# A change to a kernel

A Trainium2 kernel in raw Bass. Each change is traced through the code before it is run; then its result is given, and at the end why.

## The inputs

The reference program's inputs, by name, type and shape:

~~~text
L0_attn_hidden_states: float32 [2, 512, 256]
L0_attn_Wq: float32 [256, 2048]
L0_attn_Wk: float32 [256, 2048]
L0_attn_Wv: float32 [256, 2048]
L0_attn_Wo: float32 [2048, 256]
L0_attn_bo: float32 [256]
L0_ffn_router_w: float32 [256, 8]
L0_ffn_gate_w: float32 [8, 256, 256]
L0_ffn_up_w: float32 [8, 256, 256]
L0_ffn_down_w: float32 [8, 256, 256]
L0_ffn_shared_gate_w: float32 [256, 256]
L0_ffn_shared_up_w: float32 [256, 256]
L0_ffn_shared_down_w: float32 [256, 256]
L1_attn_Wqkv: float32 [256, 384]
L1_attn_bqkv: float32 [384]
L1_attn_Wo: float32 [256, 256]
L1_attn_bo: float32 [256]
L1_ffn_router_w: float32 [256, 8]
L1_ffn_gate_w: float32 [8, 256, 256]
L1_ffn_up_w: float32 [8, 256, 256]
L1_ffn_down_w: float32 [8, 256, 256]
L1_ffn_shared_gate_w: float32 [256, 256]
L1_ffn_shared_up_w: float32 [256, 256]
L1_ffn_shared_down_w: float32 [256, 256]
~~~

## The kernel

This version passes the check below. Parts that the changes do not touch are left out, as marked.

~~~python
from contextlib import ExitStack
import concourse.bass as bass
from concourse import mybir
F32 = mybir.dt.float32
F32R = mybir.dt.float32r
BF16 = mybir.dt.bfloat16
I32 = mybir.dt.int32
U32 = mybir.dt.uint32
ALU = mybir.AluOpType
ACT = mybir.ActivationFunctionType
AX = mybir.AxisListType
P = 128
B, S, D = 2, 512, 256
NT = B * S // P
TB = S // P
KC = D // P
# ... lines 17 to 21 left out
CH = SL // P
# ... lines 23 to 25 left out
NR = NT + E - 1
NSF = 7
NXG = 8
NU = NT + NR
def routed(u):
    return u - NSF if NSF <= u < NSF + NR else None
def shared_tile(u):
    return u if u < NSF else u - NR
NQ, NKV, HD = 32, 8, 8
# ... lines 35 to 42 stand in the diff
def build(nc, a, out):
    ctx = ExitStack()
    with ctx:
        def sem(name):
            return ctx.enter_context(nc.semaphore(name))
        def at(name, shape, dt, where):
            n = 1
            for d in shape[1:]:
                n *= d
            size = n * (2 if dt == BF16 else 4)
            t = nc.alloc_sbuf_tensor_at(name, shape, dt, offset=where[0])
            where[0] += (size + 31) // 32 * 32
            assert where[0] <= LIMIT, (name, where[0], LIMIT, here[0])
            return t
# ... lines 57 to 63 left out
        xn = xn_id[:, :, 0:D]
        in_xT = [here[0]]
        xT = at("xT", [P, KC, B * S], F32, here)
        in_y, l1_in_y = [here[0]], [here[0]]
        y = at("y", [P, NT, D], F32, here)
        ident = at("ident", [P, P], F32, here)
        identb = at("identb", [P, P], BF16, here)
        ones = at("ones", [P, P], F32, here)
# ... lines 72 to 89 left out
        zeros = at("zeros", [P, D], F32, here)
# ... lines 91 to 118 left out
        me = [here[0]]
        w_gu = at("w_gu", [P, E, KC, 2 * F], F32, me)
        in_wd = me[0]
# ... lines 122 to 136 left out
        cnt = at("cnt", [P, E], F32, me)
        cmp = at("cmp", [P, E, E], F32, me)
        tiles_of = at("tiles_of", [P, E], F32, me)
        tiles_end = at("tiles_end", [P, E], F32, me)
        row0 = at("row0", [P, E], F32, me)
        place = at("place", [P, NT, E], F32, me)
        slot_f = at("slot_f", [P, NT], F32, me)
        slot = at("slot", [P, NT], U32, me)
        past = at("past", [P, 16, E], F32, me)
# ... lines 146 to 175 stand in the diff
        routed_y = [nc.dram_tensor(f"routed_y{l}", [NR + B * S, D], F32).ap() for l in range(2)]
        x_loaded = sem("x_loaded")
        small_loaded = sem("small_loaded")
        consts = sem("consts")
        const_casts = sem("const_casts")
        zeroed = sem("zeroed")
        var_ready, rstd_ready = ([sem(f"{n}_{of}") for of in "xy"] for n in ("var_ready", "rstd_ready"))
        dve_chain = sem("dve_chain")
        xn_ready, xT_made, xT_ready = sem("xn_ready"), sem("xT_made"), sem("xT_ready")
        numbered = sem("numbered")
        x_summed = sem("x_summed")
        last_summed = sem("last_summed")
        stored = sem("stored")
        w_loaded = {n: sem(f"w_loaded_{n}") for n in ("k", "q", "v", "o")}
        w_hi_ready, w_lo_ready = ({n: sem(f"w_{p}_{n}") for n in "kq"} for p in ("hi", "lo"))
        split_hi, split_lo, xT_lo_ready = sem("split_hi"), sem("split_lo"), sem("xT_lo_ready")
        product = sem("product")
# ... lines 193 to 197 left out
        out_done = sem("out_done")
        y_ready = sem("y_ready")
        pool_chain = sem("pool_chain")
        def per_layer(name):
            return [sem(f"{name}{l}") for l in range(2)]
# ... lines 203 to 205 left out
        rank_read, logits_read = per_layer("rank_read"), per_layer("logits_read")
        slot_ready, expert_ready = per_layer("slot_ready"), per_layer("expert_ready")
        best_ready, score_ready, scaled = per_layer("best_ready"), per_layer("score_ready"), per_layer("scaled")
        scattered = per_layer("scattered")
        xg_loaded = [[sem(f"xg_loaded{l}_{i}") for i in range(NXG)] for l in range(2)]
        xgT_made, xgT_ready = per_layer("xgT_made"), per_layer("xgT_ready")
        gu_made, silu_ready, h_ready = per_layer("gu_made"), per_layer("silu_ready"), per_layer("h_ready")
        hT_made, hT_ready = per_layer("hT_made"), per_layer("hT_ready")
        d_made, yr_ready = per_layer("d_made"), per_layer("yr_ready")
# ... lines 215 to 224 stand in the diff
        av_done, oT_ready, att_ready = sem("av_done"), sem("oT_ready"), sem("att_ready")
        attT_made, proj_made = sem("attT_made"), sem("proj_made")
        att0_copied, att1_copied = sem("att0_copied"), sem("att1_copied")
# ... lines 228 to 258 left out
        def load(eng, dst, src, s):
            return eng.dma_start(dst, src).then_inc(s, 16)
        def sync_program(sp):
# ... lines 262 to 264 left out
            cols = {n: a[f"L0_attn_W{n}"].rearrange("(c p) n -> p c n", p=P) for n in "kqv"}
            rows = a["L0_attn_Wo"].rearrange("(j p) n -> p j n", p=P)
# ... lines 267 to 312 left out
        def sp_moe(sp, l):
# ... lines 314 to 316 left out
            for e in range(E):
                for i, n in enumerate(("gate", "up")):
                    load(sp, w_gu[:, e, :, i * F:(i + 1) * F], a[f"{pre}{n}_w"][e].rearrange("(c p) f -> p c f", p=P),
                         moe_w[l])
                load(sp, w_d[:, e], a[f"{pre}down_w"][e].rearrange("(c p) f -> p c f", p=P), moe_w[l])
            sp.wait_ge(scattered[l], 16 * NT)
            def fetch(r):
                if r >= NXG:
                    sp.wait_ge(yr_stored[l][(r - NXG) % 4], 16 * ((r - NXG) // 4 + 1))
                load(sp, xg[r % NXG][:], sorted_x[l][r * P:(r + 1) * P, :], xg_loaded[l][r % NXG])
# ... lines 327 to 334 stand in the diff
            rows = routed_y[l][NR:, :].rearrange("(t p) d -> p t d", p=P)
            for t in range(0, NT, 2):
                load(sp, y[:, t:t + 2, :], rows[:, t:t + 2, :], gathered[l][t // 2])
        N_CONSTS = 14
        def gpsimd_program(pool):
            g = nc.gpsimd
            count = [0]
            def link(ins):
                count[0] += 1
                ins.then_inc(pool_chain, 1)
                pool.wait_ge(pool_chain, count[0])
            def weight_lo(n, s):
                full, hi, lo = {"k": (wk_f, wk_hi, wk_lo), "q": (wq_f, wq_hi, wq_lo)}[n]
# ... lines 348 to 350 left out
                g.tensor_tensor(lo[:], full[:], hi[:].bitcast(F32), ALU.subtract).then_inc(w_lo_ready[n], 1)
# ... lines 352 to 365 left out
            for t in range(TB):
                ins = g.affine_select(out=pick[:], in_=pick[:], compare_op=ALU.not_equal, fill=1.0, base=-32 * t,
# ... lines 368 to 393 left out
        def pool_rstd(pool, of, p, half):
            sl = slice(half * TB, (half + 1) * TB)
# ... lines 396 to 399 left out
            pool.wait_ge(rstd_ready[of], 2 * n + 1)
            nc.gpsimd.tensor_tensor(shift[of][:, sl], nmean[of][:, sl], rstd[of][:, sl],
                                    ALU.mult).then_inc(rstd_ready[of], 1)
# ... lines 403 to 416 stand in the diff
                sl = slice(half * TB, (half + 1) * TB)
                pool.wait_ge(split_hi, half + 1)
                g.tensor_tensor(xn_lo[:, sl], xn[:, sl], xn_hi[:, sl].bitcast(F32), ALU.subtract).then_inc(split_lo, 1)
            pool.wait_ge(split_lo, 2)
            for b in range(B):
                for zero in (nk[b], rec_hi[b], rec_lo[b]):
                    g.memset(zero[:].bitcast(F32), 0.0).then_inc(rec_zeroed, 1)
            for s in range(NS):
                for b in range(B):
                    pool.wait_ge(dve_done, dve_through(s, ("K", b, TB - 1)))
                    hi, lo = k_hi[b][:].bitcast(F32), k_lo[b][:].bitcast(F32)
                    if s or b:
                        pool.wait_ge(product, made(s, ("S", 0, 0)) if b else made(s - 1, ("S", 1, 0)))
# ... lines 430 to 440 left out
        def pool_moe(pool, l):
# ... lines 442 to 451 left out
            if l == 0:
                pool_l1(pool)
            for r in range(NR):
# ... lines 455 to 460 stand in the diff
            def link(ins):
                count[0] += 1
                ins.then_inc(dve_chain, 1)
                dve.wait_ge(dve_chain, count[0])
            def mark(ins):
                count[0] += 1
                ins.then_inc(dve_chain, 1)
            def settle():
                dve.wait_ge(dve_chain, count[0])
            dve.wait_ge(consts, 4)
            v.tensor_copy(identb[:], ident[:]).then_inc(const_casts, 1)
# ... lines 472 to 474 left out
            def stats(src, half, make=None, y_before=0):
                of = int(src is y)
                tiles = range(half * TB, (half + 1) * TB)
# ... lines 478 to 492 left out
            def close_x(p, half):
# ... lines 494 to 496 left out
                for t in range(half * TB, (half + 1) * TB):
                    ins = v.scalar_tensor_tensor(x[:, t, :], y[:, t, :], rstd[1][:, t:t + 1], x[:, t, :],
# ... lines 499 to 515 left out
            def turn_lo(i):
                dve.wait_ge(xT_ready, i + 1)
                cols = slice(i * 256, (i + 1) * 256)
# ... lines 519 to 539 left out
        def dve_l0(dve, link, mark, settle):
# ... lines 541 to 544 left out
            for s, n in BY_DVE:
                kind, b, i = n
# ... lines 547 to 580 left out
                elif kind == "KVO":
                    ins = v.tensor_tensor(kvo_lo[b][:, 2 * i:2 * i + 2], pt[:].rearrange("p (j m) -> p j m", j=2),
                                          kvo_hi[b][:, 2 * i:2 * i + 2].bitcast(F32), ALU.subtract)
                else:
                    ins = v.tensor_tensor(q[b][:, i], q[b][:, i], pt[:], ALU.mult)
# ... lines 586 to 591 left out
        def dve_moe(dve, link, l):
# ... lines 593 to 631 left out
            for i in range(NU + 2):
# ... lines 633 to 637 left out
                if i >= 2:
# ... lines 639 to 643 left out
                    dst = y_shared[:, shared_tile(u), :] if r is None else yr[r % 4][:]
# ... lines 645 to 651 left out
        def scalar_program(act):
            def turn(p, i):
                act.wait_ge(xT_made, 4 * p + i + 1)
                cols = slice(i * 256, (i + 1) * 256)
                dst = xT_hi if p == 0 else xT
                nc.scalar.activation(dst[:, :, cols], ps[i if p else 4 + i][:].rearrange("p (c n) -> p c n", c=KC),
                                     ACT.Copy).then_inc(xT_ready, 1)
            def weight_hi(n, s):
                full, hi = {"k": (wk_f, wk_hi), "q": (wq_f, wq_hi)}[n]
# ... lines 661 to 664 left out
                nc.scalar.activation(hi[:], full[:], ACT.Copy).then_inc(w_hi_ready[n], 1)
            def normalise(p):
                for half in range(2):
                    if p == 0 and half == 1:
                        weight_hi("k", 0)
                    act.wait_ge(rstd_ready[0], 2 * (2 * p + half + 1))
# ... lines 671 to 678 stand in the diff
                        act.wait_ge(last_summed, t + 1)
                        act.wait_ge(rstd_ready[1], 2 * (2 * p + t // TB + 1))
                    nc.scalar.activation(x[:, t, :], x[:, t, :], ACT.Identity,
                                         bias=shift[1][:, t:t + 1]).then_inc(x_summed, 1)
            normalise(0)
            weight_hi("q", 0)
            for s, n in PRODUCTS:
                kind, b, i = n
                pt = bank(s, n)
                if (s, n) in BY_ACT:
                    act.wait_ge(product, made(s, n))
                    if kind == "K":
                        if s:
                            act.wait_ge(ksum_ready, (s - 1) * B + b + 1)
                        nc.scalar.activation(k_hi[b][:, i], pt[:], ACT.Relu).then_inc(act_done, 1)
                    elif kind == "G":
                        nc.scalar.activation(kx[:, i], pt[:], ACT.Copy).then_inc(act_done, 1)
                    elif kind == "Q":
                        if s:
                            act.wait_ge(q_lo_ready, ((s - 1) * B + b) * CH + i + 1)
                        nc.scalar.activation(q[b][:, i], pt[:], ACT.Relu).then_inc(act_done, 1)
                    else:
                        nc.scalar.activation(kvo_hi[b][:, 2 * i:2 * i + 2],
                                             pt[:].rearrange("p (j m) -> p j m", j=2), ACT.Copy).then_inc(act_done, 1)
                elif kind == "BC":
                    act.wait_ge(dve_done, dve_through(s, n))
                    nc.scalar.activation(q_hi[b][:, i], q[b][:, i], ACT.Copy).then_inc(q_hi_ready, 1)
                if s + 1 < NS and n == ("K", 1, TB - 1):
                    weight_hi("k", s + 1)
                if s + 1 < NS and n == ("Q", 1, CH - 1):
# ... lines 709 to 729 stand in the diff
            nc.scalar.activation(score[:], best[:], ACT.Sigmoid).then_inc(score_ready[l], 1)
            for i in range(-2, NU + 1):
                if 0 <= i < NU:
                    act.wait_ge(gu_made[l], i + 1)
                    if i >= 2:
                        act.wait_ge(h_ready[l], i - 1)
                    nc.scalar.activation(sg[i % 2][:], ps[2 + i % 2][:, 0:F], ACT.Silu).then_inc(silu_ready[l], 1)
                if 1 <= i:
# ... lines 738 to 741 left out
                    nc.scalar.activation(hT[u % 2][:], ps[4 + u % 2][:, 0:F].rearrange("p (c n) -> p c n", c=FC),
                                         ACT.Copy).then_inc(hT_ready[l], 1)
                r = i + 2 - NSF
                if 0 <= r < NR:
                    act.wait_ge(xgT_made[l], r + 1)
                    if r >= 2:
                        act.wait_ge(gu_made[l], i + 1)
                    nc.scalar.activation(xgT[r % 2][:], ps[r % 2][:, 0:D].rearrange("p (c n) -> p c n", c=KC),
# ... lines 750 to 759 stand in the diff
                            last = nc.tensor.transpose(ps[i if p else 4 + i][:, c * 256 + t % 2 * P:c * 256 + (t % 2 + 1) * P],
                                                       xn[:, t, c * P:(c + 1) * P], ident[:])
                    last.then_inc(xT_made, 1)
# ... lines 763 to 772 stand in the diff
            def out_mm(s, b, t, j):
                o = acc[b][t // 2][:, t % 2 * D:(t % 2 + 1) * D]
                tok = slice(t * P, (t + 1) * P)
                return split_mm(o, (q_hi[b][:, j, tok], q_lo[b][:, j, tok]), (kvo_hi[b][:, j], kvo_lo[b][:, j]),
                                start=(s == 0 and j == 0 and t % 2 == 0), stop=(s == NS - 1 and j == CH - 1),
                                skip_group_check=True)
            for s, n in STREAM:
                kind, b, i = n
                if kind == "OUT":
                    if i % 2 == 0:
                        pe.wait_ge(dve_done, dve_through(s, ("KVO", b, i // 2)))
                    pe.wait_ge(q_lo_ready, (s * B + b) * CH + i + 1)
# ... lines 785 to 832 left out
                elif kind == "N":
                    pe.wait_ge(dve_done, dve_through(s, ("S", b, 0)))
                    pe.wait_ge(act_done, act_through(s, ("Q", b, CH - 1)))
                    for j in range(CH):
                        for t in range(TB):
                            last = mm(pt[t * 32:(t + 1) * 32, 0:P], nk[b][:, j * 32:(j + 1) * 32],
                                      q[b][:, j, t * P:(t + 1) * P], start=(j == 0), stop=(j == CH - 1),
                                      skip_group_check=True)
# ... lines 841 to 850 left out
        def pe_moe(pe, l):
            mm = nc.tensor.matmul
# ... lines 853 to 922 left out
            for i in range(NU + 2):
# ... lines 924 to 927 left out
                if 1 <= i <= NU:
# ... lines 929 to 933 left out
                    experts[r] = pe.value_load(expert[0:1, r:r + 1], min_val=0, max_val=E - 1)
                    turn_rows(r)
# ... lines 936 to 1001 stand in the diff
                            if what[0] != "o":
                                copy_turn(what)
                    if 0 <= d < STEPS:
                        act.wait_ge(s2_made, d * GH + j + 1)
                        nc.scalar.activation(pr[d % 3][:, j], ps[4 + j % 2], ACT.Exp, scale=SCALE).then_inc(exp_ready, 1)
            for t in range(TB, NT):
# ... lines 1008 to 1147 stand in the diff
                    pe.wait_ge(max_read, 2 * STEPS)
                    if t >= 2:
                        pe.wait_ge(att0_copied, t - 1)
                    into = ps[t % 2]
                else:
                    pe.wait_ge(att_ready, NG)
                    into = ps[t]
                for c in range(KC):
                    last = nc.tensor.transpose(into[:, c * P:(c + 1) * P], xn[:, t, c * P:(c + 1) * P], ident[:])
                last.then_inc(attT_made, 1)
            def project(t):
# ... lines 1159 to 1162 left out
                else:
                    pe.wait_ge(att1_copied, t - TB + 1)
                for c in range(KC):
# ... lines 1166 to 1188 stand in the diff
                    project(c - PROJ_AT - 1)
            for t in range(TB, NT):
                turn_att(t)
            for t in range(TB, NT):
# ... lines 1193 to 1232 stand in the diff
                if t == 0 and n >= 2:
                    dve.wait_ge(max_ready, n - 1)
# ... lines 1235 to 1252 stand in the diff
            def copy_att(t):
                dve.wait_ge(attT_made, t + 1)
# ... lines 1255 to 1270 stand in the diff
                    l1_y(c - PROJ_AT - 1)
                if c == PROJ_AT + TB:
                    close_y(2, 0, lambda t: None)
# ... lines 1274 to 1276 left out
        def _(eng):
            sync_program(eng)
        @block.gpsimd
        def _(eng):
            gpsimd_program(eng)
        @block.vector
        def _(eng):
            vector_program(eng)
        @block.scalar
        def _(eng):
            scalar_program(eng)
        @block.tensor
        def _(eng):
# ... lines 1290 to 1309 left out
~~~

## The check

Each version is built for the chip and then run in the instruction-level simulator with its race detector on. The run must end, and the outputs must be finite and agree with the reference within bounds. A version can fail by a data race, a semaphore race, a deadlock, NaN or inf, wrong values, a read of memory that it has not written, or a refusal by the build. The simulator fills memory that was never written with NaN and refuses most reads of bytes that still belong to an earlier tile. The race detector takes semaphore waits and drains, with what follows from them, as order. Queue order serves between TensorE's matmuls and transposes, except in the row-tile case below; on another engine it does not order a compute instruction's write after an earlier compute instruction's read, whatever the distance. It also counts as data races, when nothing orders them, two engines on one PSUM bank and 32-partition quadrant, reads included; two matmuls from different row tiles of one tiling mode into one bank and quadrant; and two Pool instructions in which different Q7 cores both read or both write the same 16 partitions, the cores being counted from each operand's start partition. A wait on an engine's compute instruction covers its earlier compute instructions. Most reads of SBUF or PSUM bytes last written under another tensor's name are refused, padding included.

## Change 1, to the kernel above

~~~diff
--- before.py
+++ after.py
@@ -35,8 +35,10 @@
 GH = NQ // NKV
 QKV = HD * (NQ + 2 * NKV)
 KEND = HD * (NQ + NKV)
-HW = 64
-MAXAT = 6 * HD
+HW = 32
+NKT = B * NKV // GH
+Q_AT, K_AT, LO_AT = (0, 1), (0, 2), (2, 1)
+MAXAT, MAXN = 3 * HD, 3
 VW = 32
 NG = B * NKV
 SCALE = float(1.0 / HD ** 0.5)
@@ -146,30 +148,24 @@
         expert_f = at("expert_f", [P, 16], F32, me)
         expert = at("expert", [P, 16], I32, me)
         l1 = [here[0]]
-        l1_first = [l1[0]]
-        rest0 = [at(f"rest0_{i}", [P, TB, KEND], F32, l1) for i in range(2)]
-        ks0 = at("ks0", [P, TB, NKV, 2, P], BF16, l1)
-        assert l1[0] <= in_wd
-        pr = [at(f"pr{i}", [P, GH, S], F32, l1_first) for i in range(3)]
-        l1[0] = max(l1[0], l1_first[0])
+        pr = [at(f"pr{i}", [P, GH, S], F32, l1) for i in range(3)]
         qkv = at("qkv", [P, NT, QKV], F32, l1)
-        part = [[at(f"part{b}_{i}", [P, TB, KEND], BF16, l1) for i in range(3)] for b in range(B)]
         oT = at("oT", [P, S], F32, l1)
-        kT = [at(f"kT{b}", [P, NKV, 2, S], BF16, l1) for b in range(B)]
-        assert l1[0] >= me[0]
-        qs = [at(f"qs{b}", [P, TB, NQ, HW], BF16, l1) for b in range(B)]
-        ks1 = at("ks1", [P, TB, NKV, 2, P], BF16, l1)
+        kT = [at(f"kT{n}", [P, S], F32R, l1) for n in range(NKT)]
+        l1[0] = max(l1[0], me[0])
+        qs = [at(f"qs{b}", [P, TB, NQ, HW], F32, l1) for b in range(B)]
+        ks = [at(f"ks{b}", [P, TB, NKV, HW], F32, l1) for b in range(B)]
         vals = at("vals", [P, NT, NKV, VW], F32, l1)
-        bqkv = at("bqkv", [P, QKV], F32, l1)
+        bqkv, bqkv_in = (at(n, [P, QKV], F32, l1) for n in ("bqkv", "bqkv_in"))
+        wqkv_in = at("wqkv_in", [P, KC, QKV], F32, l1)
         wqkv = at("wqkv", [P, KC, QKV], F32, l1)
         wo1 = at("wo1", [P, KC, D], F32, l1)
-        rest1 = [at(f"rest1_{i}", [P, TB, KEND], F32, l1) for i in range(2)]
         mx = [at(f"mx{i}", [P, TB, GH], F32, l1) for i in range(2)]
         mr = [at(f"mr{i}", [P, TB, GH], F32, l1) for i in range(2)]
+        mp = at("mp", [P, MAXN, TB * GH], BF16, l1)
         dn = at("dn", [P, TB, GH], F32, l1)
-        rest, ks = [rest0, rest1], [ks0, ks1]
-        qT1 = [at(f"qT1_{i}", [P, 2, S], BF16, l1_in_y) for i in range(2)]
-        qT2 = [at(f"qT2_{i}", [P, 2, S], BF16, l1_in_y) for i in range(2)]
+        qT1 = [at(f"qT1_{i}", [P, S], F32R, l1_in_y) for i in range(2)]
+        qT2 = [at(f"qT2_{i}", [P, S], F32R, l1_in_y) for i in range(2)]
         psum = ctx.enter_context(nc.psum_tensor("psum", [P, 8 * 512], F32))
         ps = [psum[:, i * 512:(i + 1) * 512] for i in range(8)]
         sorted_x = [nc.dram_tensor(f"sorted_x{l}", [NR * P, D + 1], F32).ap() for l in range(2)]
@@ -215,10 +211,10 @@
         yr_stored = [[sem(f"yr_stored{l}_{i}") for i in range(4)] for l in range(2)]
         gathered = [[sem(f"gathered{l}_{t}") for t in range(0, NT, 2)] for l in range(2)]
         qkv_made, qkv_ready, turn_copied = (sem(n) for n in ("qkv_made", "qkv_ready", "turn_copied"))
-        q_stacked, k_stacked = per_layer("q_stacked"), per_layer("k_stacked")
-        ks0_consts, l1_consts = sem("ks0_consts"), sem("l1_consts")
+        k_hi_made, q_hi_made, k_stacked, q_stacked = (per_layer(n) for n in ("k_hi_made", "q_hi_made", "k_stacked", "q_stacked"))
+        l1_consts, l1_ordered = sem("l1_consts"), sem("l1_ordered")
+        vals_ready = sem("vals_ready")
         l1_loaded = sem("l1_loaded")
-        part_ready = [sem(f"part_ready{hh}") for hh in range(2)]
         turned = sem("turned")
         s1_made, max_read, max_ready = sem("s1_made"), sem("max_read"), sem("max_ready")
         s2_made, exp_ready = sem("s2_made"), sem("exp_ready")
@@ -327,8 +323,8 @@
             for r in range(NR):
                 fetch(r)
             if l == 0:
-                load(sp, wqkv[:], a["L1_attn_Wqkv"].rearrange("(c p) n -> p c n", p=P), l1_loaded)
-                load(sp, bqkv[:], a["L1_attn_bqkv"].partition_broadcast(P), l1_loaded)
+                load(sp, wqkv_in[:], a["L1_attn_Wqkv"].rearrange("(c p) n -> p c n", p=P), l1_loaded)
+                load(sp, bqkv_in[:], a["L1_attn_bqkv"].partition_broadcast(P), l1_loaded)
                 load(sp, wo1[:], a["L1_attn_Wo"].rearrange("(c p) n -> p c n", p=P), l1_loaded)
             for i in range(4):
                 sp.wait_ge(yr_stored[l][i], 16 * len([r for r in range(NR) if r % 4 == i]))
@@ -403,14 +399,25 @@
         def pool_l1(pool):
             g = nc.gpsimd
             g.memset(vals[:], 0.0).then_inc(l1_consts, 1)
-            g.memset(ks[1][:].bitcast(F32), 0.0).then_inc(l1_consts, 1)
             for b in range(B):
-                g.memset(qs[b][:, :, :, MAXAT:HW].bitcast(F32), 0.0).then_inc(l1_consts, 1)
-            pool.wait_ge(l1_consts, 4)
-            for ver in range(2):
-                at_ = ver * HW + MAXAT
-                g.memset(ks[1][:, :, :, ver, at_:at_ + 3], 1.0).then_inc(l1_consts, 1)
+                g.memset(ks[b][:, :, :, MAXAT:HW], 0.0).then_inc(l1_consts, 1)
+                g.memset(qs[b][:, :, :, MAXAT:HW], 0.0).then_inc(l1_consts, 1)
+            pool.wait_ge(l1_consts, 5)
+            for b in range(B):
+                g.memset(ks[b][:, :, :, MAXAT:MAXAT + MAXN], 1.0).then_inc(l1_consts, 1)
             g.memset(vals[:, :, :, HD:HD + 1], 1.0).then_inc(l1_consts, 1)
+        L1_CONSTS = 8
+        def order_heads(pool):
+            g = nc.gpsimd
+            pool.wait_ge(l1_loaded, 48)
+            rows = [(wqkv[:, c], wqkv_in[:, c]) for c in range(KC)] + [(bqkv[:], bqkv_in[:])]
+            for to, src in rows:
+                for s_ in range(2):
+                    cols = slice(s_ * NQ // 2 * HD, (s_ + 1) * NQ // 2 * HD)
+                    g.tensor_copy(to[:, cols].rearrange("p (h r d) -> p r h d", r=GH, d=HD),
+                                  src[:, cols].rearrange("p (r h d) -> p r h d", r=GH, d=HD)).then_inc(l1_ordered, 1)
+                g.tensor_copy(to[:, NQ * HD:], src[:, NQ * HD:]).then_inc(l1_ordered, 1)
+        L1_ORDERED = 3 * (KC + 1)
         def pool_l0(pool, link, weight_lo):
             g = nc.gpsimd
             for half in range(2):
@@ -455,6 +462,8 @@
                 pool.wait_ge(yr_ready[l], NSF + r + 1)
                 g.indirect_dma_start(routed_y[l][:, :], bass.IndirectOffsetOnAxis(
                     ap=xg[r % NXG][:, D:D + 1].bitcast(U32), axis=0), yr[r % 4][:], None).then_inc(yr_stored[l][r % 4], 16)
+            if l == 0:
+                order_heads(pool)
         def vector_program(dve):
             v = nc.vector
             count = [0]
@@ -671,8 +680,9 @@
                     for t in range(half * TB, (half + 1) * TB):
                         nc.scalar.activation(xn[:, t, :], x[:, t, :], ACT.Identity, bias=shift[0][:, t:t + 1],
                                              scale=rstd[0][:, t:t + 1]).then_inc(xn_ready, 1)
-                    turn(p, 2 * half)
-                    turn(p, 2 * half + 1)
+                    if p != 2 or half == 0:
+                        turn(p, 2 * half)
+                        turn(p, 2 * half + 1)
             def complete(p):
                 for t in range(NT):
                     if p == BLOCKS - 1:
@@ -709,21 +719,11 @@
                     weight_hi("q", s + 1)
             for p in range(1, BLOCKS):
                 normalise(p)
-                complete(p - 1)
                 if p == 2:
-                    act_l1(act)
+                    act_l1(act, turn, complete)
                 else:
+                    complete(p - 1)
                     act_moe(act, p // 2)
-                if p == 1:
-                    act.wait_ge(gu_made[0], NU)
-                    nc.scalar.activation(ks0[:].bitcast(F32).rearrange("p t g v n -> p (t g v n)").rearrange(
-                        "p (r d) -> p r d", d=D), zeros[:].unsqueeze(1).to_broadcast([P, TB * NKV * P // D, D]),
-                        ACT.Copy).then_inc(ks0_consts, 1)
-                    act.wait_ge(ks0_consts, 1)
-                    for ver in range(2):
-                        at_ = ver * HW + MAXAT
-                        nc.scalar.activation(ks0[:, :, :, ver, at_:at_ + 3], ones[:, 0:TB * NKV * 3].rearrange(
-                            "p (t g i) -> p t g i", t=TB, g=NKV), ACT.Copy).then_inc(ks0_consts, 1)
             complete(BLOCKS - 1)
         def act_moe(act, l):
             act.wait_ge(best_ready[l], 1)
@@ -750,10 +750,10 @@
                                          ACT.Copy).then_inc(xgT_ready[l], 1)
         def tensor_program(pe):
             mm = nc.tensor.matmul
-            def turn_x(p):
+            def turn_x(p, parts=range(4)):
                 if p == 0:
                     pe.wait_ge(consts, 4)
-                for i in range(4):
+                for i in parts:
                     for t in (2 * i, 2 * i + 1):
                         pe.wait_ge(xn_ready, NT * p + t + 1)
                         for c in range(KC):
@@ -763,10 +763,11 @@
             turn_x(0)
             pe_l0(pe)
             for p in range(1, BLOCKS):
-                turn_x(p)
                 if p == 2:
-                    pe_l1(pe)
+                    turn_x(p, range(2))
+                    pe_l1(pe, turn_x)
                 else:
+                    turn_x(p)
                     pe_moe(pe, p // 2)
         def pe_l0(pe):
             mm = nc.tensor.matmul
@@ -936,66 +937,74 @@
                 if i >= 2:
                     down(i - 2)
         STEPS = NG * TB
-        LAG = 7
+        LAG = 6
         PROJ_AT = STEPS + 1
         PROJ_BANK = [ps[2 + t % 2] for t in range(TB)] + ps[TB:NT]
-        QKV_BANK = (4, 5, 6, 0, 1, 2, 3, 4)
-        K1_AT = (11, 15, 19, 23, 27, 31, 35, 39)
+        QKV_BANK = (4, 5, 6, 7, 4, 5, 4, 5)
         def turns_at(c):
-            items = []
-            if c < TB:
-                items.append(("k", 0, TB + c))
-            if c in K1_AT:
-                items.append(("k", 1, K1_AT.index(c)))
-            if c % TB == 0 and c // TB + 1 < NG:
-                items.append(("q1", 0, c // TB + 1))
-            if c % TB == 1 and 0 <= (c - 5) // TB < NG:
-                items.append(("q2", 0, (c - 5) // TB))
-            if c % TB == 2 and 0 <= (c - 14) // TB < NG:
-                items.append(("o", 0, (c - 14) // TB))
-            return items
-        END = STEPS + 12
-        FIRST = [("k", 0, t) for t in range(TB)] + [("q1", 0, 0)]
+            if c % TB == 0:
+                what = ("o", (c - 12) // TB)
+            elif c % TB == 1:
+                what = ("q2", (c - 5) // TB)
+            elif c % TB == 2:
+                what = ("q1", c // TB + 1)
+            else:
+                what = ("k", (c + 5) // 16 if (c + 5) % 16 == 0 else NG)
+            return [what] if 0 <= what[1] < (NKT if what[0] == "k" else NG) else []
+        END = STEPS + LAG + 3
+        FIRST = [("k", 0), ("q1", 0)]
         TURNS = FIRST + [x_ for c_ in range(END) for x_ in turns_at(c_)]
         BY_READER = {"act": [x_ for x_ in TURNS if x_[0] != "o"], "dve": [x_ for x_ in TURNS if x_[0] == "o"]}
         def turn_no(what):
             return TURNS.index(what) + 1
         def turn_bank(n):
-            return ps[(7, 5, 6, 7, 5)[n] if n < len(FIRST) else 7]
-        LAST_IN_BANK = {3: 0, 4: 1, 5: 3}
+            return ps[6] if n == 0 else ps[7]
         def wait_read(eng, what):
             if what[0] == "o":
                 eng.wait_ge(att_ready, BY_READER["dve"].index(what) + 1)
             else:
                 eng.wait_ge(turn_copied, BY_READER["act"].index(what) + 1)
-        def act_l1(act):
+        def heads_of(ap, d=HD):
+            return ap.rearrange("p (h d) -> p h d", d=d)
+        def places(tile, b, t, at_):
+            first, n = at_[0], 2 if at_ != LO_AT else 1
+            step = at_[1] - at_[0] if n == 2 else 1
+            return tile[b][:, t].rearrange("p h (n d) -> p h n d", d=HD)[:, :, first:first + (n - 1) * step + 1:step, :]
+        def stack_hi(b, t, kind):
+            tile, n, at_, first = (qs, NQ, Q_AT, 0) if kind == "q" else (ks, NKV, K_AT, NQ * HD)
+            return nc.scalar.activation(
+                places(tile, b, t, at_).bitcast(F32R),
+                heads_of(qkv[:, b * TB + t, first:first + n * HD]).unsqueeze(2).to_broadcast([P, n, 2, HD]), ACT.Copy)
+        def stack_lo(eng, b, t, kind):
+            tile, n, first, hi, lo = (qs, NQ, 0, 0, 2) if kind == "q" else (ks, NKV, NQ * HD, 0, 1)
+            return eng.tensor_tensor(tile[b][:, t, :, lo * HD:(lo + 1) * HD],
+                                     heads_of(qkv[:, b * TB + t, first:first + n * HD]),
+                                     tile[b][:, t, :, hi * HD:(hi + 1) * HD], ALU.subtract)
+        def act_l1(act, turn_copy, complete):
             def copy_turn(what):
-                kind, b, i = what
+                kind, n = what
                 act.wait_ge(turned, turn_no(what))
-                turned_ = turn_bank(TURNS.index(what)).bitcast(BF16)
-                if kind == "k":
-                    half, t = i // TB, i % TB
-                    dst, src = kT[b][:, half * 4:half * 4 + 4, :, t * P:(t + 1) * P], turned_.rearrange(
-                        "p (g w n) -> p g w n", g=4, w=2)
-                else:
-                    dst, src = (qT1 if kind == "q1" else qT2)[i % 2][:], turned_.rearrange("p (i n) -> p i n", i=2)
-                nc.scalar.activation(dst, src, ACT.Copy).then_inc(turn_copied, 1)
-            def query_stack(hh, i):
-                act.wait_ge(part_ready[hh], i + 1)
-                for t in range(TB):
-                    stack_queries(nc.scalar, 0, t, i, HALVES[hh]).then_inc(q_stacked[0], 1)
-            for i in range(3):
-                query_stack(0, i)
-                copy_turn(FIRST[i])
-            for what in FIRST[3:]:
+                dst = kT[n] if kind == "k" else (qT1 if kind == "q1" else qT2)[n % 2]
+                nc.scalar.activation(dst[:], turn_bank(TURNS.index(what)), ACT.Copy).then_inc(turn_copied, 1)
+            def hi_parts(b, t):
+                act.wait_ge(qkv_ready, b * TB + t + 1)
+                stack_hi(b, t, "k").then_inc(k_hi_made[b], 1)
+                stack_hi(b, t, "q").then_inc(q_hi_made[b], 1)
+            act.wait_ge(l1_consts, L1_CONSTS)
+            for t in range(TB):
+                hi_parts(0, t)
+            for what in FIRST:
                 copy_turn(what)
+            turn_copy(2, 2)
+            turn_copy(2, 3)
             for c in range(END):
                 d = c - LAG
-                if c < 6 and c % 2 == 1:
-                    query_stack(1, c // 2)
-                if 0 <= d < STEPS:
-                    if d >= 3:
-                        act.wait_ge(av_done, d - 2)
+                if 1 <= c <= TB:
+                    hi_parts(1, c - 1)
+                if c == TB:
+                    complete(1)
+                if d >= 3 and d < STEPS:
+                    act.wait_ge(av_done, d - 2)
                 for j in range(GH):
                     if j == 2:
                         for what in turns_at(c):
@@ -1008,140 +1017,112 @@
                 act.wait_ge(attT_made, t + 1)
                 nc.scalar.activation(xT[:, :, t * P:(t + 1) * P],
                                      ps[t][:, 0:D].rearrange("p (c n) -> p c n", c=KC), ACT.Copy).then_inc(att1_copied, 1)
-        HALVES = (slice(0, NQ // 2), slice(NQ // 2, NQ))
-        QUERY_AT = ((0, 3), (3, 2), (5, 1))
-        def stack_queries(eng, b, t, i, heads=slice(0, NQ)):
-            at_, n = QUERY_AT[i]
-            nh = heads.stop - heads.start
-            dst = qs[b][:, t, heads, at_ * HD:(at_ + n) * HD].rearrange("p h (n d) -> p h n d", d=HD)
-            src = part[b][i][:, t, heads.start * HD:heads.stop * HD].rearrange(
-                "p (h d) -> p h d", d=HD).unsqueeze(2).to_broadcast([P, nh, n, HD])
-            if eng is nc.scalar:
-                return eng.activation(dst, src, ACT.Copy)
-            return eng.tensor_copy(dst, src)
-        def stack_keys(eng, b, ver, at_, i):
-            return eng.tensor_copy(ks[b][:, :, :, ver, ver * HW + at_ * HD:ver * HW + (at_ + 1) * HD],
-                                   part[b][i][:, :, NQ * HD:].rearrange("p t (g d) -> p t g d", d=HD))
-        KEY_PARTS = (0, 1, 2, 0, 1, 0)
         def pool_l1_loop(pool, link):
             g = nc.gpsimd
-            b = 1
-            def split(k, tiles, cols):
-                i = k // 2
-                src = qkv[:, b * TB + tiles.start:b * TB + tiles.stop, cols] if i == 0 else rest[b][i - 1][:, tiles, cols]
-                if k % 2 == 0:
-                    link(g.tensor_copy(part[b][i][:, tiles, cols], src))
-                else:
-                    link(g.tensor_tensor(rest[b][i][:, tiles, cols], src, part[b][i][:, tiles, cols], ALU.subtract))
-            SPLIT, STACK = 5, 2 * len(KEY_PARTS)
-            STEPS_OF = (SPLIT, STACK, SPLIT * TB, 3 * TB)
-            def prepare(k):
-                if k < SPLIT:
-                    return split(k, slice(0, TB), slice(NQ * HD, KEND))
-                k -= SPLIT
-                if k < STACK:
-                    ver, at_ = divmod(k, len(KEY_PARTS))
-                    return stack_keys(g, b, ver, at_, KEY_PARTS[at_]).then_inc(k_stacked[b], 1)
-                k -= STACK
-                if k < SPLIT * TB:
-                    t, k = divmod(k, SPLIT)
-                    return split(k, slice(t, t + 1), slice(0, NQ * HD))
-                t, i = divmod(k - SPLIT * TB, 3)
-                return stack_queries(g, b, t, i).then_inc(q_stacked[b], 1)
-            shares = (6, 9, 9, 9, 7, 5, 4)
-            assert sum(shares) == sum(STEPS_OF)
-            pool.wait_ge(qkv_ready, NT)
-            cols = slice(NQ // 2 * HD, NQ * HD)
-            for i in range(3):
-                src = qkv[:, 0:TB, cols] if i == 0 else rest[0][i - 1][:, :, cols]
-                g.tensor_copy(part[0][i][:, :, cols], src).then_inc(part_ready[1], 1)
-                pool.wait_ge(part_ready[1], i + 1)
-                if i < 2:
-                    link(g.tensor_tensor(rest[0][i][:, :, cols], src, part[0][i][:, :, cols], ALU.subtract))
+            pool.wait_ge(l1_consts, L1_CONSTS)
+            for t in range(TB):
+                pool.wait_ge(q_hi_made[0], t + 1)
+                stack_lo(g, 0, t, "q").then_inc(q_stacked[0], 1)
+            def values(b):
+                tiles = slice(b * TB, (b + 1) * TB)
+                g.tensor_copy(vals[:, tiles, :, 0:HD],
+                              qkv[:, tiles, KEND:QKV].rearrange("p t (g d) -> p t g d", d=HD)).then_inc(vals_ready, 1)
+            values(0)
+            def second_batch(t):
+                pool.wait_ge(k_hi_made[1], t + 1)
+                stack_lo(g, 1, t, "k").then_inc(k_stacked[1], 1)
+                pool.wait_ge(q_hi_made[1], t + 1)
+                stack_lo(g, 1, t, "q").then_inc(q_stacked[1], 1)
             for n in range(NG):
-                for k in range(sum(shares[:n]), sum(shares[:n + 1])):
-                    prepare(k)
+                if 1 <= n <= TB:
+                    second_batch(n - 1)
+                if n == TB:
+                    values(1)
                 bb, gg = n // NKV, n % NKV
                 pool.wait_ge(max_read, (n + 1) * TB * 2)
-                to = [qs[bb][:, :, gg * GH:(gg + 1) * GH, MAXAT + i] for i in range(3)]
-                m = mx[n % 2]
-                link(g.tensor_copy(to[0], m[:]))
-                link(g.tensor_tensor(mr[0][:], m[:], to[0], ALU.subtract))
-                link(g.tensor_copy(to[1], mr[0][:]))
-                link(g.tensor_tensor(mr[1][:], mr[0][:], to[1], ALU.subtract))
-                g.tensor_copy(to[2], mr[1][:]).then_inc(max_ready, 1)
-        def pe_l1(pe):
+                m = mx[n % 2][:].rearrange("p t h -> p (t h)")
+                low = [r[:].rearrange("p t h -> p (t h)") for r in mr]
+                link(g.tensor_copy(mp[:, 0], m))
+                link(g.tensor_tensor(low[0], m, mp[:, 0], ALU.subtract))
+                link(g.tensor_copy(mp[:, 1], low[0]))
+                link(g.tensor_tensor(low[1], low[0], mp[:, 1], ALU.subtract))
+                link(g.tensor_copy(mp[:, 2], low[1]))
+                g.tensor_copy(qs[bb][:, :, gg * GH:(gg + 1) * GH, MAXAT:MAXAT + MAXN],
+                              mp[:].rearrange("p i (t h) -> p t h i", h=GH)).then_inc(max_ready, 1)
+        def pe_l1(pe, turn_x):
             mm = nc.tensor.matmul
-            pe.wait_ge(l1_loaded, 48)
-            for t in range(NT):
-                pe.wait_ge(xT_ready, 4 * 2 + (t // 2 + 1 if t < 3 else max(t // 2 + 1, t % 7 - 2 if t < 7 else 4)))
-                if t >= 7:
-                    pe.wait_ge(qkv_ready, t - 6)
+            pe.wait_ge(l1_ordered, L1_ORDERED)
+            def project_qkv(t):
+                pe.wait_ge(xT_ready, 4 * 2 + t // 2 + 1)
+                if t >= TB:
+                    pe.wait_ge(qkv_ready, t - 1 if t >= 6 else TB)
                 for c in range(KC):
                     last = mm(ps[QKV_BANK[t]][:, 0:QKV], xT[:, c, t * P:(t + 1) * P], wqkv[:, c],
                               start=(c == 0), stop=(c == KC - 1))
                 last.then_inc(qkv_made, 1)
             def turn(what):
                 n = TURNS.index(what)
-                if n >= 3:
-                    wait_read(pe, TURNS[LAST_IN_BANK.get(n, n - 1)])
+                if n >= 2:
+                    wait_read(pe, TURNS[n - 1])
+                else:
+                    pe.wait_ge(qkv_ready, TB)
                 into = turn_bank(n)
-                kind, b, i = what
+                kind, i = what
+                b, u = divmod(i, 2 if kind == "k" else NKV)
                 if kind == "o":
                     pe.wait_ge(oT_ready, i + 1)
-                    for t in range(TB):
-                        last = nc.tensor.transpose(into[:, t * P:(t + 1) * P], oT[:, t * P:(t + 1) * P], ident[:])
                 elif kind == "k":
-                    pe.wait_ge(k_stacked[b], 2 * len(KEY_PARTS))
-                    half, t = i // TB, i % TB
-                    for k in range(8):
-                        last = nc.tensor.transpose(into.bitcast(BF16)[:, k * P:(k + 1) * P],
-                                                   ks[b][:, t, half * 4 + k // 2, k % 2, :], identb[:])
+                    pe.wait_ge(k_stacked[b], TB)
                 else:
-                    b, g = i // NKV, i % NKV
-                    pe.wait_ge(q_stacked[b], 3 * TB * (2 if b == 0 and g >= NKV // 2 else 1))
+                    pe.wait_ge(q_stacked[b], TB)
                     if kind == "q2":
                         pe.wait_ge(max_ready, i + 1)
-                    for k in range(2):
-                        for t in range(TB):
-                            last = nc.tensor.transpose(
-                                into.bitcast(BF16)[:, (k * TB + t) * P:(k * TB + t + 1) * P],
-                                qs[b][:, t, GH * g + 2 * k:GH * g + 2 * k + 2, :].rearrange("p h w -> p (h w)"), identb[:])
+                for t in range(TB):
+                    if kind == "o":
+                        src = oT[:, t * P:(t + 1) * P]
+                    elif kind == "k":
+                        src = ks[b][:, t, GH * u:GH * (u + 1), :].rearrange("p h w -> p (h w)")
+                    else:
+                        src = qs[b][:, t, GH * u:GH * (u + 1), :].rearrange("p h w -> p (h w)")
+                    last = nc.tensor.transpose(into[:, t * P:(t + 1) * P], src, ident[:])
                 last.then_inc(turned, 1)
             def scores1(c, i):
                 n, t = c // TB, c % TB
-                b, g = n // NKV, n % NKV
                 if 2 * c + i >= 2:
                     pe.wait_ge(max_read, 2 * c + i - 1)
                 if t == 0 and i == 0:
-                    wait_read(pe, ("q1", 0, n))
-                    if g in (0, NKV // 2):
-                        wait_read(pe, ("k", b, TB - 1 if g == 0 else 2 * TB - 1))
+                    wait_read(pe, ("q1", n))
+                    wait_read(pe, ("k", n // GH))
                 for ver in range(2):
-                    last = mm(ps[2 * i + ver], qT1[n % 2][:, i, t * P:(t + 1) * P], kT[b][:, g, ver, :],
-                              start=True, stop=True)
+                    rows = slice((2 * i + ver) * HW, (2 * i + ver + 1) * HW)
+                    last = mm(ps[2 * i + ver], qT1[n % 2][rows, t * P:(t + 1) * P], kT[n // GH][rows, :], start=True, stop=True)
                 last.then_inc(s1_made, 1)
             def scores2(d, i):
                 n, kc = d // TB, d % TB
-                b, g = n // NKV, n % NKV
+                if d == 0:
+                    pe.wait_ge(qkv_ready, NT)
                 if kc == 0 and i == 0:
-                    wait_read(pe, ("q2", 0, n))
+                    wait_read(pe, ("q2", n))
                 for ver in range(2):
                     k = d * GH + 2 * i + ver
                     if k >= 2:
                         pe.wait_ge(exp_ready, k - 1)
-                    mm(ps[4 + ver], kT[b][:, g, ver, kc * P:(kc + 1) * P], qT2[n % 2][:, i, :], start=True,
+                    rows = slice((2 * i + ver) * HW, (2 * i + ver + 1) * HW)
+                    mm(ps[4 + ver], kT[n // GH][rows, kc * P:(kc + 1) * P], qT2[n % 2][rows, :], start=True,
                        stop=True).then_inc(s2_made, 1)
-            def weigh(d):
+            def weigh(d, half):
                 n, kc = d // TB, d % TB
-                b, g = n // NKV, n % NKV
                 pe.wait_ge(exp_ready, (d + 1) * GH)
-                if kc == 0 and n:
-                    pe.wait_ge(oT_ready, n)
+                if half == 0 and kc == 0:
+                    pe.wait_ge(vals_ready, n // NKV + 1)
+                    if n:
+                        pe.wait_ge(oT_ready, n)
+                cols = slice(half * S // 2, (half + 1) * S // 2)
                 for j in range(GH):
-                    last = mm(ps[6][j * VW:(j + 1) * VW, :], vals[:, b * TB + kc, g, :], pr[d % 3][:, j],
-                              start=(kc == 0), stop=(kc == TB - 1), skip_group_check=True)
-                last.then_inc(av_done, 1)
+                    last = mm(ps[6][j * VW:(j + 1) * VW, cols], vals[:, n // NKV * TB + kc, n % NKV // GH * GH + j, :], pr[d % 3][:, j, cols],
+                              start=(kc == 0 and half == 0), stop=(kc == TB - 1), skip_group_check=True)
+                if half:
+                    last.then_inc(av_done, 1)
             def turn_att(t):
                 if t < TB:
                     pe.wait_ge(att_ready, NKV)
@@ -1166,23 +1147,31 @@
                     last = mm(PROJ_BANK[t][:, 0:D], xT[:, c, t * P:(t + 1) * P], wo1[:, c],
                               start=(c == 0), stop=(c == KC - 1))
                 last.then_inc(proj_made, 1)
+            for t in range(TB):
+                project_qkv(t)
+            turn_x(2, range(2, 4))
             for what in FIRST:
                 turn(what)
-            pe.wait_ge(qkv_ready, NT)
             for c in range(END):
                 d = c - LAG
                 if c < STEPS:
                     scores1(c, 0)
-                if 0 <= d - 2 < STEPS:
-                    weigh(d - 2)
                 if 0 <= d < STEPS:
                     scores2(d, 0)
+                if 0 <= d - 2 < STEPS and (d - 2) % TB:
+                    weigh(d - 2, 0)
                 for what in turns_at(c):
                     turn(what)
                 if c < STEPS:
                     scores1(c, 1)
                 if 0 <= d < STEPS:
                     scores2(d, 1)
+                if c < TB:
+                    project_qkv(TB + c)
+                if 0 <= d - 2 < STEPS:
+                    if (d - 2) % TB == 0:
+                        weigh(d - 2, 0)
+                    weigh(d - 2, 1)
                 if 0 <= c - PROJ_AT < TB:
                     turn_att(c - PROJ_AT)
                 if 1 <= c - PROJ_AT <= TB:
@@ -1193,40 +1182,19 @@
                 project(t)
         def dve_l1(dve, link, mark, settle, close_y, close_x):
             v = nc.vector
-            dve.wait_ge(l1_loaded, 48)
+            dve.wait_ge(l1_ordered, L1_ORDERED)
+            dve.wait_ge(l1_consts, L1_CONSTS)
             def take(t):
                 dve.wait_ge(qkv_made, t + 1)
                 v.tensor_tensor(qkv[:, t, :], ps[QKV_BANK[t]][:, 0:QKV], bqkv[:], ALU.add).then_inc(qkv_ready, 1)
+            def key_lo(t):
+                dve.wait_ge(k_hi_made[0], t + 1)
+                stack_lo(v, 0, t, "k").then_inc(k_stacked[0], 1)
             for t in range(TB):
                 take(t)
-            dve.wait_ge(qkv_ready, TB)
-            keys = slice(NQ * HD, KEND)
-            src = qkv[:, 0:TB, keys]
-            for i in range(3):
-                link(v.tensor_copy(part[0][i][:, :, keys], src))
-                if i < 2:
-                    link(v.tensor_tensor(rest[0][i][:, :, keys], src, part[0][i][:, :, keys], ALU.subtract))
-                    src = rest[0][i][:, :, keys]
-            dve.wait_ge(l1_consts, 7)
-            dve.wait_ge(ks0_consts, 3)
-            for ver in range(2):
-                for at_, i in enumerate(KEY_PARTS):
-                    stack_keys(v, 0, ver, at_, i).then_inc(k_stacked[0], 1)
-            def query_step(k):
-                i, cols = k // 2, slice(0, NQ // 2 * HD)
-                src = qkv[:, 0:TB, cols] if i == 0 else rest[0][i - 1][:, :, cols]
-                if k % 2 == 0:
-                    v.tensor_copy(part[0][i][:, :, cols], src).then_inc(part_ready[0], 1)
-                    dve.wait_ge(part_ready[0], i + 1)
-                else:
-                    link(v.tensor_tensor(rest[0][i][:, :, cols], src, part[0][i][:, :, cols], ALU.subtract))
-            for k in range(5):
-                query_step(k)
-                if k < NT - TB:
-                    take(TB + k)
-            dve.wait_ge(qkv_ready, NT)
-            mark(v.tensor_copy(vals[:, :, :, 0:HD], qkv[:, :, KEND:QKV].rearrange("p t (g d) -> p t g d", d=HD)))
-            settle()
+                if t:
+                    key_lo(t - 1)
+            key_lo(TB - 1)
             def maximum(c, i):
                 n, t = c // TB, c % TB
                 dve.wait_ge(s1_made, 2 * c + i + 1)
@@ -1235,18 +1203,13 @@
                 v.tensor_reduce(mx[n % 2][:, t, 2 * i:2 * i + 2], psum[:, i * 1024:(i + 1) * 1024].rearrange(
                     "p (h n) -> p h n", h=2), AX.X, ALU.max, negate=True).then_inc(max_read, 1)
             def outputs(n):
-                b, g = n // NKV, n % NKV
-                dve.wait_ge(turned, turn_no(("o", 0, n)))
+                b, half, h_ = n // NKV, n % NKV // GH, n % GH
+                dve.wait_ge(turned, turn_no(("o", n)))
                 o = ps[7].rearrange("p (t h w) -> p t h w", t=TB, h=GH)
                 link(v.reciprocal(dn[:], o[:, :, :, HD]))
-                for t in range(TB):
-                    ins = v.tensor_tensor(
-                        xn[:, b * TB + t, g * GH * HD:(g + 1) * GH * HD].rearrange("p (h d) -> p h d", d=HD),
-                        o[:, t, :, 0:HD], dn[:, t, :].unsqueeze(2).to_broadcast([P, GH, HD]), ALU.mult)
-                    if t < TB - 1:
-                        mark(ins)
-                    else:
-                        ins.then_inc(att_ready, 1)
+                v.tensor_tensor(
+                    xn[:, b * TB:(b + 1) * TB, :].rearrange("p t (s r h d) -> p t s r h d", s=2, r=GH, d=HD)[:, :, half, :, h_, :],
+                    o[:, :, :, 0:HD], dn[:].unsqueeze(3).to_broadcast([P, TB, GH, HD]), ALU.mult).then_inc(att_ready, 1)
             def l1_y(t):
                 dve.wait_ge(proj_made, t + 1)
                 v.tensor_tensor(y[:, t, :], PROJ_BANK[t][:, 0:D], bo1[:], ALU.add).then_inc(y_ready, 1)
@@ -1255,16 +1218,17 @@
                 v.tensor_copy(xT[:, :, t * P:(t + 1) * P],
                               ps[t % 2][:, 0:D].rearrange("p (c n) -> p c n", c=KC)).then_inc(att0_copied, 1)
             for c in range(END):
-                if c < STEPS:
-                    maximum(c, 0)
-                if c % TB == 0 and c >= 12 and (c - 12) // TB < NG:
-                    n = (c - 12) // TB
+                n = (c - 12) // TB if c % TB == 0 and c >= 12 else -1
+                if 0 <= n < NG:
                     dve.wait_ge(av_done, (n + 1) * TB)
                     v.tensor_copy(oT[:], ps[6]).then_inc(oT_ready, 1)
                 if c < STEPS:
+                    maximum(c, 0)
                     maximum(c, 1)
-                if c % TB == 2 and 0 <= (c - 14) // TB < NG:
-                    outputs((c - 14) // TB)
+                if c < TB:
+                    take(TB + c)
+                if 0 <= n < NG:
+                    outputs(n)
                 if 0 <= c - PROJ_AT < TB:
                     copy_att(c - PROJ_AT)
                 if 1 <= c - PROJ_AT <= TB:
~~~

### Trace

1. The diff, in order.
- Constants: `HW = 32`, `NKT = 4`, slot tables `Q_AT`, `K_AT`, `LO_AT`, `MAXAT = 24`, `MAXN = 3`.
- SBUF: `rest`, `part`, `ks0`, `ks1` go. `kT` (4 tiles) and `qT1`/`qT2` become F32R `[P, S]`; `qs`, `ks` become F32; `bqkv_in`, `wqkv_in`, `mp` are new.
- Semaphores: `k_hi_made`, `q_hi_made`, `l1_ordered`, `vals_ready` are new; `part_ready`, `ks0_consts` go.
- SP loads into the `_in` tiles. Pool: new memsets, `order_heads`, new loop.
- ACT: `normalise(2)` omits `turn(2, 2)` and `turn(2, 3)`; these and `complete(1)` move into `act_l1`.
- PE: `turn_x(2)` splits into parts 0-1 and 2-3; half of the QKV projections move into the loop; scores use 32-row tiles; `weigh` is halved.
- DVE: `take`, `key_lo`, `maximum` and `outputs` are reordered.

2. Constants and ordering. `pool_l1` makes 1 + 4 = 5 memsets, waits for 5, then makes 2 + 1: 8 = `L1_CONSTS`. `order_heads` makes three copies for each of three rows: 9 = `L1_ORDERED`. It first waits `l1_loaded, 48`, three loads of 16. PE and DVE wait for `l1_ordered` at 9, so `wqkv` and `bqkv` are written under their own names before being read, and `wo1` has landed by then too.

3. Does the head permutation agree at both ends? The source `(r h d)` with r the KV head inside a half goes to `(h r d)`, so group h holds query h of four KV heads, slot r belonging to KV head r. `ks` transposes four KV heads in the same slots, and `outputs` writes `[:, :, half, :, h_, :]` of `(s r h d)`. These agree. The slots also agree: queries hold hi, hi, lo and keys hold hi, lo, hi, giving three products, and slots 24..26 carry ones against the negated maxima.

4. Space. Printed buffers after `me`: `qs` stays at 32768 bytes in total; `ks1` (16384) and `rest1` (10240) go, while `ks` (8192), the `_in` tiles (4608) and `mp` (96) arrive. That is shrinkage. The `me` end is left out, but `l1[0] = max(l1[0], me[0])` covers it.

5. Batch 0 preparation. PE: `turn_x(2, range(2))` writes ps[0], ps[1], which ACT reads through `turn(2, 0)` and `turn(2, 1)`, making `xT_ready` 9 and 10. `project_qkv(0..3)` waits for 9, 9, 10, 10 and writes banks 4, 5, 6, 7. DVE `take` reads them, and `qkv_ready` reaches 4. This also closes ps[0] and ps[1] for later use: PE has seen `xT_ready` at 10.

6. Next on PE comes `turn_x(2, range(2, 4))`. With p = 2 the destination is `ps[i if p else 4 + i]`, so ps[2] and ps[3]; `xT_made` goes to 11 and 12. Then `turn(("k", 0))` goes to ps[6] and `turn(("q1", 0))` to ps[7], both after `qkv_ready` at 4, which covers the takes of banks 6 and 7.

7. ACT in the same span: four `hi_parts(0, t)`, then `for what in FIRST: copy_turn(what)`, making `turn_copied` 1 and 2, and only then `turn_copy(2, 2)` and `turn_copy(2, 3)`. These read ps[2] and ps[3] and raise `xT_ready` to 11 and 12. Who keeps PE from writing those banks before then?

8. PE loop, c = 0. `scores1(0, 0)`: 2c + i = 0, so no `max_read` wait; t = 0 and i = 0, so it waits for ("q1", 0) and ("k", 0), `turn_copied` at 2 at most. It writes ps[0], ps[1]. d = -6, so neither `scores2` nor `weigh` runs. `turns_at(0)` gives ("o", -3), filtered out. `scores1(0, 1)`: 2c + i = 1, under the `>= 2` test; i = 1 skips the other waits. Its matmuls write `ps[2 * i + ver]`, which is ps[2] and ps[3].

9. Could another wait carry the order? The largest `xT_ready` PE has waited for is 10. `project_qkv(TB + c)`, with its wait for 11, stands after `scores1(c, 1)`. `turn_copied` at 2 covers ACT instructions up to the second copy, while both `turn_copy` calls come later on ACT's queue. `qkv_ready` at 4 comes from DVE work that depends only on parts 0 and 1. Pool's `q_stacked` depends on `q_hi_made`, also before the copies. No chain reaches ACT's reads of ps[2] and ps[3].

10. The finding: PE's score matmuls at c = 0, i = 1 and ACT's `turn_copy(2, 2)` and `turn_copy(2, 3)` touch the same banks and quadrants unordered. The Trainium skill's PSUM page says an engine pair on one bank and quadrant must be semaphore-guarded and that the chip does not arbitrate. In the version before, all four parts were copied in `normalise(2)`, and the QKV loop waited for `xT_ready` up to 12 ahead of any scores; that wait left with the move.

11. Remaining projections. t = 4, 5 wait for `qkv_ready` 4; t = 6 waits for 5 (bank 4 taken), t = 7 for 6 (bank 5 taken). `scores2(0, 0)` at c = 6 waits for `qkv_ready` 8. Banks 4 and 5 are covered.

12. Row tiles. In `scores2`, ps[4] gets row tile 0 (i = 0) and row tile 2 (i = 1). The wait `exp_ready, k - 1` covers the exponential of k - 2, itself after `s2_made` for k - 2, so the writes are separated. `scores1` keeps one row tile per bank.

13. `weigh`: at kc = 0 half 0 has `start`, clearing the bits of each quadrant's bank; half 1 follows without `start` and overwrites where they are clear. For group 1, `oT_ready` is waited before the clear. This gives correct sums.

14. Progress. ("q2", 0) at c = 5 needs `max_ready` 1, from `max_read` 8 at c = 3. ("o", 0) at c = 12 needs `av_done` 4, from `weigh(3, 1)` at c = 11. The last ("o", 15) falls at c = 72, inside `END` = 73. No cycle appears, so the run gets as far as step 8's access.

15. Forecast. The missing order on ps[2] and ps[3] holds on every schedule, since no semaphore path exists, and it is met at the first trip of the loop. Overwritten `xT` source data, hence wrong values, would only follow from it. The race detector should report a data race between TensorE and ScalarE in PSUM.

Verdict before the run: it fails with a data race (chance of passing: 4 in 100).

### Result

The version failed with a data race.

~~~text
PsumBankConflict: PSUM bank conflict (core 0): PE WRITE(psum) and the earlier Activation READ(psum) both use PSUM bank 2, partitions 0-31, and nothing orders them: the earlier instruction is Activation instruction #251 and engine PE is only synchronized with Activation instructions through #250.
Prior Instruction I-3210 : ACT Activation wait:S[xT_made]>=11 out=[dt.float32@xT_51_set+512:[[2048, 128], [1024, 2], [1, 256]]] in=[dt.float32@psum_set+1024:[[4096, 128], [1, 512]], 0, 1, 0] func=ActivationFunctionType.Copy  update:S[xT_ready]++1
Current Instruction I-6765 :  PE Matmult out=[dt.float32@psum_set+1024:[[4096, 128], [1, 512]]] in=[dt.float32r@kT0_168_set+32768:[[512, 32], [1, 512]], dt.float32r@qT1_0_188_set+32768:[[512, 32], [1, 128]]] start_tensor_calc=True stop_tensor_calc=True tile_size=(32, 128) tile_position=(64, 0) 
~~~

## Trying a fix

Steps 8 to 10 found this: Activation's read, waiting for `xT_made` at 11, is `turn_copy(2, 2)` on bank 2; the PE Matmult at `tile_position=(64, 0)` is `scores1(0, 1)`. PE needs `xT_ready` at 12 there, which also covers `turn_copy(2, 3)` on bank 3.

~~~diff
--- before.py
+++ after.py
@@ -1091,4 +1091,6 @@
                 if 2 * c + i >= 2:
                     pe.wait_ge(max_read, 2 * c + i - 1)
+                elif i == 1:
+                    pe.wait_ge(xT_ready, 4 * 2 + 4)
                 if t == 0 and i == 0:
                     wait_read(pe, ("q1", n))
~~~

The new branch runs only at c = 0, i = 1, and orders both bank reads before the first writes of ps[2] and ps[3]. ACT reaches 12 without needing any score: `turn_x(2, range(2, 4))` and both FIRST turns precede the wait on PE, so no cycle arises. No space or count changes. The remaining risk is a later fault that the early stop hid, for instance around the moved `complete(1)` or in left-out lines. Chance of passing: 85 in 100.

The patched version passed the check.

The run confirms that the added wait closes the conflict, and no second fault appeared; the patched version was not run on a chip. The patch cures the fault. It holds `scores1(0, 1)`, and the PE work queued after it, until the two late copies are done. A wait before `for c in range(END)` would also serve, but would hold back `scores1(0, 0)` too. The "first writes of ps[2] and ps[3]" named before the run of the patch are only the first score writes: `turn_x(2, range(2, 4))` writes both banks earlier.

## Why change 1 failed

The deciding rule, in the check's description and the Trainium skill's PSUM page, is that two engines on one bank and quadrant need an order. The page says the chip does not arbitrate: an overlap raises an error and may return wrong data. An actual overlap was not run on a chip. Even without one, nothing keeps the matmul from overwriting the transposes before they are copied. Before the change, the QKV loop awaited all four copies ahead of any score.

The trace in hindsight. The trace's forecast was right. Steps 7 to 10 decided it, and they hold. The message names bank 2 alone; the same missing order on ps[3] follows from the code. The pass of the patched version bears out, for the simulator only, steps 11 to 14: the reuse of banks 4 and 5, the row tiles, the halved `weigh` and progress to `END`. Step 4 left the end of `me` open because its lines are left out, and rested on `l1[0] = max(l1[0], me[0])`; that the build went through agrees with it.

To carry over. When PSUM copies are moved behind other work on the reading engine, check the first trip of the loop that reuses those banks: a guard such as `if 2 * c + i >= 2` skips the first writes, which then must be ordered after the bank's former reader, by a wait of their own or by an earlier wait that covers that reader, as `xT_ready` at 10 does here for ps[0] and ps[1].
